# A change to a kernel

A Trainium2 kernel in raw Bass. Each change is traced through the code before it is run; then its result is given, and at the end why.

## The inputs

From the reference program:

~~~python
kernel_name = 'mk_adaln_d2_jaxref_r4_1b90d4'
~~~

The reference program's inputs, by name, type and shape:

~~~text
L0_attn_x: float32 [2, 2048, 256]
L0_attn_ln_scale: float32 [256]
L0_attn_ln_bias: float32 [256]
L0_attn_wq: float32 [256, 256]
L0_attn_wk: float32 [256, 256]
L0_attn_wv: float32 [256, 256]
L0_ffn_ln_scale: float32 [256]
L0_ffn_ln_bias: float32 [256]
L0_ffn_gate_w: float32 [8, 256]
L0_ffn_Wg: float32 [8, 256, 512]
L0_ffn_Wu: float32 [8, 256, 512]
L0_ffn_Wd: float32 [8, 512, 256]
L0_ffn_sWg: float32 [256, 512]
L0_ffn_sWu: float32 [256, 512]
L0_ffn_sWd: float32 [512, 256]
L0_c: float32 [2, 256]
L0_wmod: float32 [256, 1536]
L1_attn_norm1_w: float32 [256]
L1_attn_norm2_w: float32 [256]
L1_attn_g_wq: float32 [256, 256]
L1_attn_g_kv_down: float32 [256, 64]
L1_attn_g_k_up: float32 [64, 64]
L1_attn_g_v_up: float32 [64, 64]
L1_attn_g_wo: float32 [256, 256]
L1_attn_l_wq: float32 [256, 256]
L1_attn_l_wk: float32 [256, 64]
L1_attn_l_wv: float32 [256, 64]
L1_attn_l_wo: float32 [256, 256]
L1_ffn_wf: float32 [256, 256]
L1_ffn_uf: float32 [256, 256]
L1_ffn_bf: float32 [256]
L1_ffn_wi: float32 [256, 256]
L1_ffn_ui: float32 [256, 256]
L1_ffn_bi: float32 [256]
L1_ffn_wc: float32 [256, 256]
L1_ffn_uc: float32 [256, 256]
L1_ffn_bc: float32 [256]
L1_ffn_wo: float32 [256, 256]
L1_ffn_uo: float32 [256, 256]
L1_ffn_bo: float32 [256]
L1_ffn_in_c: float32 [256]
L1_c: float32 [2, 256]
L1_wmod: float32 [256, 1536]
~~~

## The kernel

This version passes the check below. Parts that the changes do not touch are left out, as marked.

~~~python
from contextlib import ExitStack
import numpy as np
import concourse.bass as bass
from concourse import mybir
F32 = mybir.dt.float32
BF16 = mybir.dt.bfloat16
I32 = mybir.dt.int32
ACT = mybir.ActivationFunctionType
ALU = mybir.AluOpType
AX = mybir.AxisListType
P = 128
B, S, D = 2, 2048, 256
T = B * S
NT = T // P
TB = S // P
KT = D // P
H, HD = 16, 16
KVH = 4
GH = 4
G = B * H // GH
CH = 512
NC = S // CH
WIN = 64
VW = 32
Q_PARTS = (0, 0, 1, 1, 0, 2)
K_PARTS = (0, 1, 0, 1, 2, 0)
NP_ = len(Q_PARTS)
ROWS = NP_ * HD
SHIFT = 3
# ... lines 30 to 32 left out
        self.eng, self.sem, self.n = eng, sem, 0
# ... lines 34 to 40 left out
    def sb(self, name, shape, dt=F32):
        return self.ctx.enter_context(self.nc.sbuf_tensor(f"{self.tag}_{name}", shape, dt))
# ... lines 43 to 49 left out
    def sem(self, name):
        return self.ctx.enter_context(self.nc.semaphore(f"{self.tag}_{name}"))
# ... lines 52 to 55 left out
        sc = Scope(nc, ctx, tag)
# ... lines 57 to 118 left out
def token_stats(nc, step, b, src, eps, rms, work, asked):
    tiles = slice(b * TB, (b + 1) * TB)
    stats, mean, rstd, tmp, _ = (w[:, tiles] for w in work)
# ... lines 122 to 126 left out
    step(nc.vector.tensor_tensor(tmp, stats[:, :, 1], stats[:, :, 4], ALU.subtract))
# ... lines 128 to 134 left out
def norms(nc, tag, passes, loads=(), x_sum=None, last_sum=None, turned=None):
    with ExitStack() as ctx:
        sc = Scope(nc, ctx, tag)
        works = [tuple(sc.sb(f"{name}{p}", [P, NT] + more) for name, more in
                       (("stats", [6]), ("mean", []), ("rstd", []), ("tmp", []), ("offset", []))) for p in range(len(passes))]
        loaded, asked, rooted, ready, applied, dve, pooled, pool_own = (
            sc.sem(n) for n in ("loaded", "asked", "rooted", "ready", "applied", "dve", "pooled", "pool_own"))
        scaled, bank_ready, bank_copied = sc.sem("scaled"), sc.sem("bank_ready"), sc.sem("bank_copied")
        bank = [sc.ps(f"bank{i}", [P, KT, 2 * P]) for i in range(4)] if turned else []
# ... lines 144 to 147 left out
        def _(sp):
            for dst, source in loads:
                sp.dma_start(dst, source).then_inc(loaded, 16)
        @block.tensor
        def _(pe):
            if not turned:
                return
            src, ident = passes[-1][1], turned[1]
# ... lines 156 to 169 left out
        def _(act):
            for p, (src, dst, *_r) in enumerate(passes):
# ... lines 172 to 182 left out
            if turned:
                for n in range(NT // 2):
                    act.wait_ge(bank_ready, n + 1)
                    nc.scalar.activation(turned[0][:, :, 2 * n * P:2 * (n + 1) * P], bank[n % 4][:],
                                         ACT.Copy).then_inc(bank_copied, 1)
        @block.gpsimd
        def _(pool):
            step = Chain(pool, pool_own)
            if loads:
                pool.wait_ge(loaded, 16 * len(loads))
# ... lines 193 to 196 left out
            for p, (_, dst, _, _, factor, addend) in enumerate(passes):
                for b in range(B):
                    pool.wait_ge(applied, own * (B * p + b + 1))
                    on_rows(nc.gpsimd, step, b, True, dst, dst, factor, ALU.mult)
                    if addend is not None:
# ... lines 202 to 206 left out
        def scale_own(step, p, b):
# ... lines 208 to 210 left out
            if not rms:
                for n in range(tiles.start, tiles.stop):
                    last = nc.vector.scalar_tensor_tensor(dst[:, n, :], src[:, n, :], mean[:, n:n + 1], factor(b)[:, 0, :],
                                                          ALU.subtract, ALU.mult)
# ... lines 215 to 221 left out
        def _(v):
            step = Chain(v, dve)
            if loads:
                v.wait_ge(loaded, 16 * len(loads))
# ... lines 226 to 231 left out
            for p, (_, _, _, rms, _, _) in enumerate(passes):
# ... lines 233 to 253 left out
def row_load(row, source):
    return row[:], source.rearrange("(o n d) -> o n d", o=1, n=1).to_broadcast([P, 1, D])
def transpose_tokens(nc, tag, src, dst, ident):
    pairs = NT // 2
    with ExitStack() as ctx:
        sc = Scope(nc, ctx, tag)
        bank = [sc.ps(f"bank{i}", [P, KT, 2 * P]) for i in range(4)]
        turned, copied_act, copied_dve = (sc.sem(n) for n in ("turned", "copied_act", "copied_dve"))
        block = ctx.enter_context(nc.Block())
        @block.tensor
        def _(pe):
            for n in range(pairs):
# ... lines 266 to 271 left out
                last.then_inc(turned, 1)
# ... lines 273 to 275 left out
        def _(act):
            for n in range(0, pairs, 2):
                act.wait_ge(turned, n + 1)
                nc.scalar.activation(out(n), bank[n % 4][:], ACT.Copy).then_inc(copied_act, 1)
        @block.vector
        def _(v):
            for n in range(1, pairs, 2):
                v.wait_ge(turned, n + 1)
                nc.vector.tensor_copy(out(n), bank[n % 4][:]).then_inc(copied_dve, 1)
def split_and_store(nc, tag, jobs, make_chunk, loads):
    with ExitStack() as ctx:
        sc = Scope(nc, ctx, tag)
        bank = [sc.ps(f"bank{i}", [P, CH]) for i in range(8)]
        part = [[sc.sb(f"part{i}_{n}", [P, S], BF16) for n in range(3)] for i in range(2)]
        rest = [sc.sb(f"rest{i}", [P, CH]) for i in range(2)]
        made, high, rest1, mid, low = (sc.sem(n) for n in ("made", "high", "rest1", "mid", "low"))
        loaded = sc.sem("loaded")
        stored = [sc.sem(f"stored{i}") for i in range(2)]
        block = ctx.enter_context(nc.Block())
        chunks = [(n, job, c) for n, job in enumerate(jobs) for c in range(NC)]
        stores_before = [0] * len(jobs)
        for n in range(2, len(jobs)):
            stores_before[n] = stores_before[n - 2] + len(jobs[n - 2][2])
        @block.sync
        def _(sp):
            for out, source in loads:
                sp.dma_start(out, source).then_inc(loaded, 16)
            for n, (_, rows, stores) in enumerate(jobs):
                sp.wait_ge(low, NC * (n + 1))
                sp.wait_ge(mid, NC * (n + 1))
                sp.wait_ge(high, NC * (n + 1))
                for view, which in stores:
                    sp.dma_start(view, part[n % 2][which][0:rows, :]).then_inc(stored[n % 2], 16)
            for i in range(2):
                total = sum(len(job[2]) for job in jobs[i::2])
                if total:
                    sp.wait_ge(stored[i], 16 * total)
        @block.tensor
        def _(pe):
            if loads:
                pe.wait_ge(loaded, 16 * len(loads))
            for m, (n, job, c) in enumerate(chunks):
                if m >= 8:
                    pe.wait_ge(rest1, m - 8 + 1)
                make_chunk(job, c, bank[m % 8]).then_inc(made, 1)
        def middle(act, m):
            n, (_, rows, _s), c = chunks[m]
            act.wait_ge(rest1, m + 1)
            nc.scalar.activation(part[n % 2][1][0:rows, c * CH:(c + 1) * CH], rest[m % 2][0:rows, :],
                                 ACT.Copy).then_inc(mid, 1)
        @block.scalar
        def _(act):
            for m, (n, (_, rows, _s), c) in enumerate(chunks):
                cols = slice(c * CH, (c + 1) * CH)
                act.wait_ge(made, m + 1)
                if n >= 2 and c == 0:
                    act.wait_ge(stored[n % 2], 16 * stores_before[n])
                nc.scalar.activation(part[n % 2][0][0:rows, cols], bank[m % 8][0:rows, :], ACT.Copy).then_inc(high, 1)
                if m >= 1:
                    middle(act, m - 1)
            middle(act, len(chunks) - 1)
        def lowest(v, m):
            n, (_, rows, _s), c = chunks[m]
            cols = slice(c * CH, (c + 1) * CH)
            v.wait_ge(mid, m + 1)
            nc.vector.tensor_tensor(part[n % 2][2][0:rows, cols], rest[m % 2][0:rows, :],
                                    part[n % 2][1][0:rows, cols], ALU.subtract).then_inc(low, 1)
        @block.vector
        def _(v):
            for m, (n, (_, rows, _s), c) in enumerate(chunks):
                v.wait_ge(high, m + 1)
                if m >= 2:
                    v.wait_ge(low, m - 1)
                nc.vector.tensor_tensor(rest[m % 2][0:rows, :], bank[m % 8][0:rows, :],
                                        part[n % 2][0][0:rows, c * CH:(c + 1) * CH], ALU.subtract).then_inc(rest1, 1)
                if m >= 1:
                    lowest(v, m - 1)
            lowest(v, len(chunks) - 1)
def part_rows(scratch, first, rows):
    return [(scratch[n, first:first + rows, :], n) for n in range(3)]
def load_split(eng, dst, scratch, first, j0, j1, blocks, loaded):
    for block, n in enumerate(blocks):
        rows = scratch[n, bass.ds(first + j0 * HD, (j1 - j0) * HD), :]
        eng.dma_start(dst[block * HD:(block + 1) * HD, j0:j1, :],
# ... lines 360 to 388 stand in the diff
            with eng.Fori(0, G // 2 - 1) as pair:
                one(pair, 0, True)
# ... lines 391 to 436 stand in the diff
                    pool.wait_ge(pv_done, steps * (g - 1) + 2)
                nc.gpsimd.tensor_copy(v_st[i][:, :, :, 0:HD],
                                      values[:, bass.ds(g, 1), :, :].rearrange("p g i (j d) -> p (g i) j d", d=HD)).then_inc(v_ready, 1)
            one(0, 0)
            one(0, 1)
            with pool.Fori(1, G // 2) as pair:
                one(pair, 0)
                one(pair, 1)
        def scores(pe, i, c, kt, half):
# ... lines 446 to 527 stand in the diff
            with act.Fori(0, G) as g:
                with act.Fori(0, NC) as c:
                    for kt in range(TB):
                        s = steps * g + TB * c + kt
                        act.wait_ge(pv_done, s + 1)
                        for half in range(2):
                            act.wait_ge(scores_ready, 2 * s + half + 1)
                            nc.scalar.activation(prob[2 * (kt % 2) + half][:], score[half][:], ACT.Exp,
                                                 scale=scale).then_inc(exp_done, 1)
        @block.vector
# ... lines 538 to 587 stand in the diff
    for c in range(NC):
        per = CH // P
        for kt in range(per * (c + 1)):
            skip = max(0, kt - per * c) * P
            plan.append((c, c * CH + skip, CH - skip, kt, 0 if kt >= per * c else None))
    return plan
def window_plan():
    plan = []
    for qt in range(TB):
        plan.append((qt, qt * P, P, qt, 0))
        if qt:
            plan.append((qt, qt * P, WIN, qt - 1, P))
    return plan
def masked_attention(nc, tag, q_parts, k_parts, values, o_rows, mask, identb, plan, span, scale):
    steps = len(plan)
    spans = S // span
    with ExitStack() as ctx:
        sc = Scope(nc, ctx, tag)
        q_st = [sc.sb(f"q{i}", [ROWS, GH, S], BF16) for i in range(2)]
        k_st = [sc.sb(f"k{i}", [ROWS, S], BF16) for i in range(2)]
        v_st = [sc.sb(f"v{i}", [P, TB, VW]) for i in range(2)]
        prob = [sc.sb(f"prob{i}", [P, 2, CH]) for i in range(4)]
        o_sb = [sc.sb(f"o{i}", [P, S]) for i in range(2)]
        score = [sc.ps(f"score{i}", [P, 2, CH]) for i in range(3)]
        o_ps = [sc.ps(f"o_ps{i}", [P, CH]) for i in range(2)]
        loaded = [sc.sem(f"loaded{i}") for i in range(2)]
        o_stored = [sc.sem(f"o_stored{i}") for i in range(2)]
        v_ready, v_blank = sc.sem("v_ready"), sc.sem("v_blank")
        scores_ready, exp_done, pv_done, o_copied = (sc.sem(n) for n in ("scores_ready", "exp_done", "pv_done", "o_copied"))
        block = ctx.enter_context(nc.Block())
        first_of = {}
        last_of = {}
        for n, (c, *_r) in enumerate(plan):
            first_of.setdefault(c, n)
            last_of[c] = n
        jobs = 2 * steps
        def buffer_before(e):
            if e >= 3:
                return e - 3
            return max(x for x in range(jobs) if x % 3 == e) - jobs
        @block.sync
        def _(sp):
            def load_group(pair, i):
                g = 2 * pair + i
                for block_, n in enumerate(Q_PARTS):
                    sp.dma_start(q_st[i][block_ * HD:(block_ + 1) * HD, :, :],
                                 q_parts[n, bass.ds(g * GH * HD, GH * HD), :].rearrange("(j d) t -> d j t", d=HD)
                                 ).then_inc(loaded[i], 16)
                for block_, n in enumerate(K_PARTS):
                    sp.dma_start(k_st[i][block_ * HD:(block_ + 1) * HD, :],
                                 k_parts[n, bass.ds(g * HD, HD), :]).then_inc(loaded[i], 16)
            def store(pair, i):
                g = 2 * pair + i
                for c in range(spans):
                    sp.wait_ge(o_copied, spans * g + c + 3)
                    sp.dma_start(o_rows[bass.ds(g, 1), :, c * span:(c + 1) * span].rearrange("g p n -> (g p) n"),
                                 o_sb[i][:, c * span:(c + 1) * span]).then_inc(o_stored[i], 16)
            load_group(0, 0)
            load_group(0, 1)
            with sp.Fori(0, G // 2 - 1) as pair:
                for i in range(2):
                    store(pair, i)
                    load_group(pair + 1, i)
            for i in range(2):
                store(G // 2 - 1, i)
            for i in range(2):
                sp.wait_ge(o_stored[i], 16 * spans * (G // 2 + 1))
        @block.gpsimd
        def _(pool):
            for i in range(2):
                nc.gpsimd.memset(v_st[i][:], 0.0).then_inc(v_blank, 1)
                pool.wait_ge(v_blank, 2 * i + 1)
                nc.gpsimd.memset(v_st[i][:, :, HD:HD + 1], 1.0).then_inc(v_blank, 1)
            pool.wait_ge(v_blank, 4)
            def one(pair, i):
                g = 2 * pair + i
                if not isinstance(pair, int):
                    pool.wait_ge(pv_done, steps * (g - 1) + 2)
                nc.gpsimd.tensor_copy(v_st[i][:, :, 0:HD],
                                      values[:, bass.ds(g, 1), :, :].rearrange("p g i n -> p (g i) n")).then_inc(v_ready, 1)
            one(0, 0)
            one(0, 1)
            with pool.Fori(1, G // 2) as pair:
# ... lines 671 to 673 left out
        def _(pe):
            nc.tensor.sem_inc(exp_done, jobs)
            nc.tensor.sem_inc(pv_done, 2)
            nc.tensor.sem_inc(o_copied, 2)
            def scores(i, g, n):
                _, q0, w, kt, masked = plan[n]
                for half in range(2):
                    e = 2 * n + half
                    pe.wait_ge(exp_done, jobs * (g + 1) + buffer_before(e) + 1)
                    out = score[e % 3]
                    for j in range(2):
                        last = nc.tensor.matmul(out[:, j, 0:w], k_st[i][:, kt * P:(kt + 1) * P],
                                                q_st[i][:, 2 * half + j, q0:q0 + w], start=True, stop=True)
                    if masked is not None:
                        for j in range(2):
                            m = min(w, P)
                            last = nc.tensor.matmul(out[:, j, 0:m], identb[:], mask[:, masked:masked + m],
                                                    start=False, stop=True, skip_group_check=True)
                    last.then_inc(scores_ready, 1)
            with pe.Fori(0, G // 2) as pair:
                for i in range(2):
                    g = 2 * pair + i
                    pe.wait_ge(loaded[i], 16 * 2 * NP_ * (pair + 1))
                    scores(i, g, 0)
                    pe.wait_ge(v_ready, g + 1)
                    for n, (c, q0, w, kt, masked) in enumerate(plan):
                        if n + 1 < steps:
                            scores(i, g, n + 1)
                        if n == first_of[c]:
                            pe.wait_ge(o_copied, spans * g + c + 1)
                        pe.wait_ge(exp_done, jobs * (g + 1) + 2 * n + 2)
                        at = q0 - c * span
                        for head in range(GH):
                            last = nc.tensor.matmul(o_ps[c % 2][head * VW:(head + 1) * VW, at:at + w], v_st[i][:, kt, :],
                                                    prob[2 * (n % 2) + head // 2][:, head % 2, 0:w],
# ... lines 709 to 711 left out
        def _(act):
            nc.scalar.sem_inc(o_stored[0], 16 * spans)
            nc.scalar.sem_inc(o_stored[1], 16 * spans)
            with act.Fori(0, G // 2) as pair:
                for i in range(2):
                    g = 2 * pair + i
                    for n, (c, q0, w, kt, masked) in enumerate(plan):
                        act.wait_ge(pv_done, steps * g + n + 1)
                        for half in range(2):
                            e = 2 * n + half
                            act.wait_ge(scores_ready, jobs * g + e + 1)
                            nc.scalar.activation(prob[2 * (n % 2) + half][:, :, 0:w], score[e % 3][:, :, 0:w], ACT.Exp,
                                                 scale=scale).then_inc(exp_done, 1)
        @block.vector
        def _(v):
            with v.Fori(0, G // 2) as pair:
                for i in range(2):
                    g = 2 * pair + i
                    v.wait_ge(o_stored[i], 16 * spans * (pair + 1))
                    for c in range(spans):
                        v.wait_ge(pv_done, steps * g + last_of[c] + 1 + 2)
                        nc.vector.tensor_copy(o_sb[i][:, c * span:(c + 1) * span], o_ps[c % 2][:, 0:span]).then_inc(o_copied, 1)
def gather_heads(nc, tag, o_rows, att, ident):
    hg = H // GH
    with ExitStack() as ctx:
        sc = Scope(nc, ctx, tag)
        rows = [sc.sb(f"rows{b}", [P, hg, S]) for b in range(B)]
        inverse = [sc.sb(f"inverse{i}", [P, H, 1]) for i in range(2)]
        bank = [sc.ps(f"bank{i}", [P, H, VW]) for i in range(4)]
        loaded = [sc.sem(f"loaded{b}") for b in range(B)]
        turned, inverted, scaled = (sc.sem(n) for n in ("turned", "inverted", "scaled"))
        block = ctx.enter_context(nc.Block())
        @block.sync
        def _(sp):
            for b in range(B):
                sp.dma_start(rows[b][:], o_rows[b * hg:(b + 1) * hg].rearrange("g p t -> p g t")).then_inc(loaded[b], 16)
        @block.tensor
        def _(pe):
            for n in range(NT):
# ... lines 751 to 755 left out
                for g in range(hg):
                    last = nc.tensor.transpose(bank[n % 4][:, g * GH:(g + 1) * GH, :].rearrange("p h n -> p (h n)"),
                                               rows[b][:, g, i * P:(i + 1) * P], ident[:])
                last.then_inc(turned, 1)
        @block.vector
        def _(v):
            for n in range(NT + 1):
                if n < NT:
                    v.wait_ge(turned, n + 1)
                    if n >= 2:
                        v.wait_ge(scaled, n - 1)
                    nc.vector.reciprocal(inverse[n % 2][:], bank[n % 4][:, :, HD:HD + 1]).then_inc(inverted, 1)
                if n >= 1:
                    v.wait_ge(inverted, n)
                    nc.vector.tensor_tensor(att[:, n - 1, :].rearrange("p (h n) -> p h n", n=HD),
                                            bank[(n - 1) % 4][:, :, 0:HD],
                                            inverse[(n - 1) % 2][:].to_broadcast([P, H, HD]), ALU.mult).then_inc(scaled, 1)
def project_split(nc, tag, xt, scratches, w_sb, w_loads):
    jobs = []
    for which, scratch in enumerate(scratches):
        for b in range(B):
            for half in range(2):
                jobs.append(((which, b, half), P, part_rows(scratch, b * D + half * P, P)))
    def make_chunk(job, c, bank):
        (which, b, half), _, _ = job
        for k in range(KT):
            last = nc.tensor.matmul(bank[:], w_sb[which][:, k, half * P:(half + 1) * P],
                                    xt[:, k, b * S + c * CH:b * S + (c + 1) * CH], start=k == 0, stop=k == KT - 1)
        return last
    split_and_store(nc, tag, jobs, make_chunk, w_loads)
def token_projection(nc, tag, lhs, kparts, rhs, width, out_of, loads=()):
    with ExitStack() as ctx:
        sc = Scope(nc, ctx, tag)
        bank = [sc.ps(f"bank{i}", [P, CH]) for i in range(6)]
        loaded, made, copied_act, copied_dve = (sc.sem(n) for n in ("loaded", "made", "copied_act", "copied_dve"))
        block = ctx.enter_context(nc.Block())
        @block.sync
        def _(sp):
            for out, source in loads:
                sp.dma_start(out, source).then_inc(loaded, 16)
        @block.tensor
        def _(pe):
            if loads:
                pe.wait_ge(loaded, 16 * len(loads))
# ... lines 800 to 819 left out
QK = (H + KVH) * HD
ROPE_HEADS = 14
def rope_and_norm(nc, tag, qkv, tables):
    nh = H + KVH
    with ExitStack() as ctx:
        sc = Scope(nc, ctx, tag)
        cos, sin = sc.sb("cos", [P, TB, HD // 2]), sc.sb("sin", [P, TB, HD // 2])
        halves = sc.sb("halves", [P, 4, TB, nh, HD // 2])
        square = [halves[:, 2 * b:2 * b + 2].rearrange("p a i h n -> p (a i h n)")
                  .rearrange("p (i h n) -> p i h n", h=nh, n=HD) for b in range(B)]
        total = [sc.sb(f"total{b}", [P, TB, nh]) for b in range(B)]
        loaded, dve, pool_own, rotated_dve, rotated_pool, squared, asked, rooted, inverted, pooled = (
            sc.sem(n) for n in ("loaded", "dve", "pool_own", "rotated_dve", "rotated_pool", "squared", "asked", "rooted",
                                "inverted", "pooled"))
        block = ctx.enter_context(nc.Block())
        def qk(b, heads):
            return qkv[:, b * TB:(b + 1) * TB, 0:QK].rearrange("p i (h n) -> p i h n", n=HD)[:, :, heads, :]
        def rotate(eng, step, b, heads, rotated):
            x = qk(b, heads)
            n = heads.stop - heads.start
            half = [halves[:, i, :, heads, :] for i in range(4)]
            even, odd = x[:, :, :, 0::2], x[:, :, :, 1::2]
            c, s = (t[:].rearrange("p i (h n) -> p i h n", h=1).to_broadcast([P, TB, n, HD // 2]) for t in (cos, sin))
            eng.tensor_tensor(half[0], even, c, ALU.mult)
            eng.tensor_tensor(half[1], odd, s, ALU.mult)
            eng.tensor_tensor(half[2], even, s, ALU.mult)
            step(eng.tensor_tensor(half[3], odd, c, ALU.mult))
            step(eng.tensor_tensor(even, half[0], half[1], ALU.subtract))
            eng.tensor_tensor(odd, half[2], half[3], ALU.add).then_inc(rotated, 1)
        def divide(eng, b, heads):
            x = qk(b, heads)
            n = heads.stop - heads.start
            inverse = total[b][:, :, heads].rearrange("p i (h n) -> p i h n", n=1)
            return eng.tensor_tensor(x, x, inverse.to_broadcast([P, TB, n, HD]), ALU.mult)
        first, others = slice(0, ROPE_HEADS), slice(ROPE_HEADS, nh)
# ... lines 855 to 881 left out
        def _(v):
            step = Chain(v, dve)
            v.wait_ge(loaded, 32)
            for b in range(B):
                if b:
                    v.wait_ge(rotated_dve, b)
                rotate(nc.vector, step, b, first, rotated_dve)
            for b in range(B):
                v.wait_ge(squared, b + 1)
                step(nc.vector.tensor_reduce(total[b][:], square[b], AX.X, ALU.add))
                nc.vector.tensor_scalar(total[b][:], total[b][:], 1.0 / HD, 1e-6, ALU.mult, ALU.add).then_inc(asked, 1)
# ... lines 893 to 895 left out
                step(divide(nc.vector, b, first))
def split_heads(nc, tag, qkv, ident, q_parts, k_parts):
    jobs = []
    for b in range(B):
        for half in range(2):
# ... lines 901 to 903 left out
        (b, col, rows), _, _ = job
# ... lines 905 to 911 left out
        sc = Scope(nc, ctx, tag)
        bank = [sc.ps(f"bank{i}", [P, D]) for i in range(4)]
        loaded, made, added = (sc.sem(n) for n in ("loaded", "made", "added"))
# ... lines 915 to 933 left out
NE = 8
# ... lines 935 to 938 left out
SLOTS = TILES * P
# ... lines 940 to 942 left out
def route(nc, tag, xt, gate_cols, consts, weight, slot, expert_of, h, rows):
    ne = NT * NE
    with ExitStack() as ctx:
        sc = Scope(nc, ctx, tag)
        gate = sc.sb("gate", [P, KT, NE])
        before, ones, back, tiles = sc.sb("before", [P, P]), sc.sb("ones", [P, P]), sc.sb("back", [P, 1, NE]), sc.sb("tiles", [P, TILES, 1])
        prob, left, hot, taken, pos = (sc.sb(n, [P, NT, NE]) for n in ("prob", "left", "hot", "taken", "pos"))
        hots = [sc.sb(f"hots{i}", [P, NT, NE]) for i in range(2)]
        sums, best, first, total = (sc.sb(n, [P, NT, 1]) for n in ("sums", "best", "first", "total"))
# ... lines 952 to 954 left out
        count, count_i, ends, base = sc.sb("count", [P, NE]), sc.sb("count_i", [P, NE], I32), sc.sb("ends", [P, NE]), sc.sb("base", [P, 1, NE])
        owner = sc.sb("owner", [P, TILES, NE])
        owned = sc.sb("owned", [P, TILES])
        at = sc.sb("at", [P, NT])
        blank = sc.sb("blank", [P, 8, D])
        logits, inside, whole = (sc.ps(n, [P, NT, NE]) for n in ("logits", "inside", "whole"))
        loaded, dve, logits_ready, centred, exp_done, counted, ranks_ready, routed, blank_set, blanked, copied = (
            sc.sem(n) for n in ("loaded", "dve", "logits_ready", "centred", "exp_done", "counted", "ranks_ready",
# ... lines 963 to 966 left out
        def _(sp):
            sp.dma_start(gate[:], gate_cols).then_inc(loaded, 16)
            for dst, source in zip((before, ones, back, tiles), consts):
                sp.dma_start(dst[:], source).then_inc(loaded, 16)
            sp.wait_ge(blank_set, 1)
            for n in range(NT, TILES, 8):
                sp.dma_start(rows[n * P:(n + 8) * P, :].rearrange("(i p) d -> p i d", p=P), blank[:]).then_inc(blanked, 16)
            sp.dma_start(rows[0:T, :].rearrange("(i p) d -> p i d", p=P), h[:]).then_inc(copied, 16)
# ... lines 975 to 987 left out
        def _(act):
            act.wait_ge(centred, 1)
            nc.scalar.activation(prob[:], prob[:], ACT.Exp).then_inc(exp_done, 1)
        @block.vector
        def _(v):
# ... lines 993 to 1000 left out
            tt(prob[:], logits[:], per_expert(best[:]), ALU.subtract).then_inc(centred, 1)
            v.wait_ge(exp_done, 1)
# ... lines 1003 to 1054 left out
def experts(nc, tag, rows, results, expert_of, w_gate, w_up, w_down, ident):
    with ExitStack() as ctx:
        sc = Scope(nc, ctx, tag)
# ... lines 1058 to 1066 left out
        loaded = [sc.sem(f"loaded{i}") for i in range(2)]
# ... lines 1068 to 1072 left out
        def steps(eng, one):
# ... lines 1074 to 1082 left out
        def _(sp):
            def load(t, i):
                at_least(sp, x_turned, t - 1)
                sp.dma_start(x_sb[i][:], rows[bass.ds(t * P, P), :]).then_inc(loaded[i], 16)
            def store(t, i):
                sp.wait_ge(y_copied, t + 1)
                sp.dma_start(results[bass.ds(t * P, P), :], y_sb[i][:]).then_inc(stored[i], 16)
# ... lines 1090 to 1184 left out
        sc = Scope(nc, ctx, tag)
        acc = [sc.sb(f"acc{i}", [P, D]) for i in range(bufs)]
        picked = [[sc.sb(f"picked{i}_{n}", [P, D]) for n in range(2)] for i in range(bufs)]
        loaded = [sc.sem(f"loaded{i}") for i in range(bufs)]
# ... lines 1189 to 1216 left out
def recurrent_cell(nc, tag, xt, x, gate, w_dram, biases, c0_cols, ident, out):
    names = ("wf", "uf", "wi", "ui", "wc", "uc", "wo", "uo")
    with ExitStack() as ctx:
        sc = Scope(nc, ctx, tag)
# ... lines 1221 to 1231 left out
        loaded = [sc.sem(f"loaded{i}") for i in range(len(names))]
        small, start_ready, dve, bias0_ready = sc.sem("small"), sc.sem("start_ready"), sc.sem("dve"), sc.sem("bias0_ready")
        made, gated, mixed, h_done, turned, scaled, summed, stored = (
            sc.sem(n) for n in ("made", "gated", "mixed", "h_done", "turned", "scaled", "summed", "stored"))
# ... lines 1236 to 1255 left out
        def _(pe):
# ... lines 1257 to 1277 left out
            def turn(n):
                pe.wait_ge(h_done, KT * (n + 1))
                for q in range(2):
# ... lines 1281 to 1287 left out
                    last.then_inc(turned, 1)
            for n, (t, c) in enumerate(outs):
                for m in range(KT):
# ... lines 1291 to 1294 left out
                    pe.wait_ge(mixed, KT * (NC + c + 1))
# ... lines 1296 to 1321 left out
        def _(v):
# ... lines 1323 to 1338 left out
            for n, (t, c) in enumerate(outs):
                for q in range(2):
                    k = 2 * n + q
                    v.wait_ge(turned, k + 1)
# ... lines 1343 to 1350 left out
        sc = Scope(nc, ctx, "constants")
        masks_sb = sc.sb("masks_sb", [P, 2, P + WIN])
        loaded, cast = sc.sem("loaded"), sc.sem("cast")
# ... lines 1354 to 1369 left out
def adaln_layers(nc, i, out):
    q_parts = nc.dram_tensor("q_parts", (3, B * D, S), BF16).ap()
    k_parts = nc.dram_tensor("k_parts", (3, B * D, S), BF16).ap()
    k1_parts = nc.dram_tensor("k1_parts", (3, B * KVH * HD, S), BF16).ap()
    o_rows = nc.dram_tensor("o_rows", (G, P, S), F32).ap()
    rows = nc.dram_tensor("expert_rows", (SLOTS, D), F32).ap()
# ... lines 1376 to 1378 left out
    with ExitStack() as ctx:
# ... lines 1380 to 1392 left out
        with ExitStack() as stage:
            values = keep(stage, "values0", [P, G, TB, GH * HD])
            with ExitStack() as inner:
                xt = keep(inner, "xt0", [P, KT, T])
                with ExitStack() as normed:
                    h, hn = keep(normed, "h0", [P, NT, D]), keep(normed, "hn0", [P, NT, D])
                    row = [keep(normed, f"row0_{n}", [P, 1, D]) for n in range(2)]
                    norms(nc, "n0", [(x, h, 1e-5, False, mod_row(CA), mod_row(SA)), (h, hn, 1e-6, False, *weight_rows(row))],
                          loads=[(x[:], i["L0_attn_x"].rearrange("b (i p) d -> p (b i) d", p=P)),
# ... lines 1402 to 1413 left out
        with ExitStack() as stage:
# ... lines 1415 to 1417 left out
            with ExitStack() as inner:
                h = keep(inner, "h1", [P, NT, D])
                xt = keep(inner, "xt1", [P, KT, T])
                with ExitStack() as normed:
# ... lines 1422 to 1425 left out
                    norms(nc, "n1", [(x, h, 1e-5, False, mod_row(CB), mod_row(SB)), (h, att, 1e-5, False, *weight_rows(row))],
                          loads=[row_load(row[0], i["L0_ffn_ln_scale"]), row_load(row[1], i["L0_ffn_ln_bias"])],
# ... lines 1428 to 1439 left out
        with ExitStack() as stage:
# ... lines 1441 to 1449 left out
            norms(nc, "n4", [(x, hid, 1e-5, False, mod_row(CB), mod_row(SB))], x_sum=(x, mod_row(GA), hid),
                  turned=(xt, ident))
# ... lines 1452 to 1454 left out
def load_weights(nc, i, w_gate, w_up, w_down):
    with ExitStack() as ctx:
        loaded = ctx.enter_context(nc.semaphore("expert_weights_loaded"))
        block = ctx.enter_context(nc.Block())
        @block.sync
        def _(sp):
            for dst, routed, shared in ((w_gate, "Wg", "sWg"), (w_up, "Wu", "sWu"), (w_down, "Wd", "sWd")):
                for e in range(NE + 1):
                    source = i[f"L0_ffn_{routed}"][e] if e < NE else i[f"L0_ffn_{shared}"]
                    sp.dma_start(dst[:, :, e, :], source.rearrange("(k p) n -> p k n", p=P)).then_inc(loaded, 16)
            sp.wait_ge(loaded, 16 * 3 * (NE + 1))
def layer1_attention(nc, i, kind, before, hn, hid, ident, identb, mask, q_parts, k_parts, o_rows, plan, span):
    with ExitStack() as stage:
# ... lines 1468 to 1470 left out
        with ExitStack() as heads:
            qkv = keep(heads, "qkv", [P, NT, QK])
            with ExitStack() as inner:
                xt = keep(inner, "xt", [P, KT, T])
                row = keep(inner, "row", [P, 1, D])
                norms(nc, f"{kind}n", before + [(hid, hn, 1e-6, True, lambda b: row[:], None)],
                      loads=[row_load(row, i["L1_attn_norm1_w" if kind == "g" else "L1_attn_norm2_w"])], turned=(xt, ident))
# ... lines 1478 to 1508 left out
def latent_projection(nc, tag, xt, w_sb, latent, loads):
    width = KVH * HD
    with ExitStack() as ctx:
        sc = Scope(nc, ctx, tag)
        bank = [sc.ps(f"bank{n}", [P, CH]) for n in range(4)]
        loaded, made, copied = (sc.sem(n) for n in ("loaded", "made", "copied"))
        block = ctx.enter_context(nc.Block())
        @block.sync
        def _(sp):
            for out, source in loads:
                sp.dma_start(out, source).then_inc(loaded, 16)
        @block.tensor
        def _(pe):
            pe.wait_ge(loaded, 16 * len(loads))
# ... lines 1523 to 1538 left out
    both = np.stack([np.cos(angle), np.sin(angle)]).astype(np.float32)
    return np.ascontiguousarray(both.reshape(2, TB, P, HD // 2).transpose(0, 2, 1, 3))
def constants():
    eye = np.eye(P, dtype=np.float32)
    key, query = np.mgrid[0:P, 0:P]
    ahead = np.concatenate([query - key, (query - key)[:, 0:WIN] + P], axis=1)
# ... lines 1545 to 1580 left out
~~~

## The check

Each version is built for the chip and then run in the instruction-level simulator with its race detector on. The run must end, and the outputs must be finite and agree with the reference within bounds. A version can fail by a data race, a semaphore race, a deadlock, NaN or inf, wrong values, a read of memory that it has not written, or a refusal by the build. The simulator fills memory that was never written with NaN and refuses most reads of bytes that still belong to an earlier tile. The race detector takes semaphore waits and drains, with what follows from them, as order. Queue order serves between TensorE's matmuls and transposes, except in the row-tile case below; on another engine it does not order a compute instruction's write after an earlier compute instruction's read, whatever the distance. It also counts as data races, when nothing orders them, two engines on one PSUM bank and 32-partition quadrant, reads included; two matmuls from different row tiles of one tiling mode into one bank and quadrant; and two Pool instructions in which different Q7 cores both read or both write the same 16 partitions, the cores being counted from each operand's start partition. A wait on an engine's compute instruction covers its earlier compute instructions. Most reads of SBUF or PSUM bytes last written under another tensor's name are refused, padding included.

## Change 1, to the kernel above

~~~diff
--- before.py
+++ after.py
@@ -360,29 +360,32 @@
                       rows.rearrange("(j d) t -> d j t", d=HD)).then_inc(loaded, 16)
 def full_attention(nc, q_parts, k_parts, values, o_rows, identf, scale):
     steps = NC * TB
-    units = TB * 4
+    per = CH // P
+    units = GH * per * NC
+    turn_at = 4
+    uses = units + 1
+    ahead = 2
     with ExitStack() as ctx:
         sc = Scope(nc, ctx, "a0")
-        q_st = [sc.sb(f"q{i}", [ROWS + SHIFT, GH, S], BF16) for i in range(2)]
+        q_st = [sc.sb(f"q{i}", [ROWS + SHIFT, NC, GH, CH], BF16) for i in range(2)]
         k_st = [sc.sb(f"k{i}", [ROWS + SHIFT, GH, S], BF16) for i in range(2)]
         v_st = [sc.sb(f"v{i}", [P, TB, GH, VW]) for i in range(2)]
         prob = [sc.sb(f"prob{i}", [P, 2, CH]) for i in range(4)]
         o_sb = [sc.sb(f"o{i}", [P, S]) for i in range(2)]
         peak = sc.sb("peak", [P, units])
         top = sc.sb("top", [P, P])
-        shift = [sc.sb(f"shift{i}", [GH * TB, P], BF16) for i in range(3)]
-        left = [sc.sb(f"left{i}", [GH * TB, P]) for i in range(2)]
+        shift = [sc.sb(f"shift{i}", [GH * per, P], BF16) for i in range(3)]
+        left = [sc.sb(f"left{i}", [GH * per, P]) for i in range(2)]
         score = [sc.ps(f"score{i}", [P, 2, CH]) for i in range(2)]
         o_ps = sc.ps("o_ps", [P, CH])
         wide = [sc.ps(f"wide{i}", [P, CH]) for i in range(3)]
         first_loaded = [sc.sem(f"first_loaded{i}") for i in range(2)]
         rest_loaded = [sc.sem(f"rest_loaded{i}") for i in range(2)]
-        shift_loaded = [sc.sem(f"shift_loaded{i}") for i in range(2)]
         o_stored = [sc.sem(f"o_stored{i}") for i in range(2)]
         v_ready, v_blank, ones_set = (sc.sem(n) for n in ("v_ready", "v_blank", "ones_set"))
         scores_ready, exp_done, pv_done, o_copied = (sc.sem(n) for n in ("scores_ready", "exp_done", "pv_done", "o_copied"))
-        wide_ready, wide_used, top_ready, top_turned, shift_ready = (
-            sc.sem(n) for n in ("wide_ready", "wide_used", "top_ready", "top_turned", "shift_ready"))
+        wide_ready, wide_used, top_ready, shift_ready, shift_loaded = (
+            sc.sem(n) for n in ("wide_ready", "wide_used", "top_ready", "shift_ready", "shift_loaded"))
         dve = sc.sem("dve")
         block = ctx.enter_context(nc.Block())
         def groups(eng, one):
@@ -391,46 +394,59 @@
                 one(pair, 1, True)
             one(G // 2 - 1, 0, True)
             one(G // 2 - 1, 1, False)
-        def load_group(sp, pair, i):
-            rows = (2 * pair + i) * GH * HD
-            load_split(sp, q_st[i], q_parts, rows, 0, 1, Q_PARTS, first_loaded[i])
-            load_split(sp, k_st[i], k_parts, rows, 0, 1, K_PARTS, first_loaded[i])
-            load_split(sp, q_st[i], q_parts, rows, 1, GH, Q_PARTS, rest_loaded[i])
-            load_split(sp, k_st[i], k_parts, rows, 1, GH, K_PARTS, rest_loaded[i])
-        def load_shift(sp, g, i):
-            sp.wait_ge(shift_ready, g + 1)
+        def load_part(sp, i, group, j0, j1, loaded):
+            first = group * GH * HD + j0 * HD
+            for block_, n in enumerate(Q_PARTS):
+                for j in range(j0, j1):
+                    sp.dma_start(q_st[i][block_ * HD:(block_ + 1) * HD, :, j, :],
+                                 q_parts[n, bass.ds(first + (j - j0) * HD, HD), :].rearrange("d (c t) -> d c t", t=CH)
+                                 ).then_inc(loaded[i], 16)
+            for block_, n in enumerate(K_PARTS):
+                sp.dma_start(k_st[i][block_ * HD:(block_ + 1) * HD, j0:j1, :],
+                             k_parts[n, bass.ds(first, (j1 - j0) * HD), :].rearrange("(j d) t -> d j t", d=HD)
+                             ).then_inc(loaded[i], 16)
+        def loads(heads):
+            return 16 * NP_ * (heads + 1)
+        def load_group(sp, i, group):
+            load_part(sp, i, group, 0, 1, first_loaded)
+            load_part(sp, i, group, 1, GH, rest_loaded)
+        def load_shift(sp, m, i, c):
+            sp.wait_ge(shift_ready, m + 2)
             for n in range(SHIFT):
-                sp.dma_start(q_st[i][ROWS + n:ROWS + n + 1, :, :].rearrange("o j t -> o (j t)")
-                             .rearrange("o (a b) -> o a b", b=P), shift[n][:]).then_inc(shift_loaded[i], 16)
+                sp.dma_start(q_st[i][ROWS + n:ROWS + n + 1, bass.ds(c, 1), :, :].rearrange("o c j t -> o (c j t)")
+                             .rearrange("o (a b) -> o a b", b=P), shift[n][:]).then_inc(shift_loaded, 16)
         @block.sync
         def _(sp):
             load_group(sp, 0, 0)
-            load_group(sp, 0, 1)
-            load_shift(sp, 0, 0)
             def store(i, g, c):
                 sp.wait_ge(o_copied, NC * g + c + 2)
-                sp.dma_start(o_rows[bass.ds(g, 1), :, bass.ds(c * CH, CH)].rearrange("g p n -> (g p) n"),
-                             o_sb[i][:, bass.ds(c * CH, CH)]).then_inc(o_stored[i], 16)
+                sp.dma_start(o_rows[bass.ds(g, 1), :, bass.ds(c * CH, CH)]
+                             .rearrange("g p n -> (g p) n"), o_sb[i][:, bass.ds(c * CH, CH)]).then_inc(o_stored[i], 16)
             def one(pair, i, more):
                 g = 2 * pair + i
+                m = NC * g
+                if more:
+                    sp.wait_ge(exp_done, 2 * steps * g + 2)
+                    load_group(sp, 1 - i, g + 1)
                 with sp.Fori(0, NC - 1) as c:
+                    load_shift(sp, m + c + 1, i, c + 1)
                     store(i, g, c)
                 if more:
-                    load_shift(sp, g + 1, 1 - i)
-                if more and not isinstance(pair, int):
-                    sp.wait_ge(scores_ready, 2 * steps * (g + 1))
-                    load_group(sp, pair + 1, i)
+                    load_shift(sp, m + NC, 1 - i, 0)
                 store(i, g, NC - 1)
+            load_shift(sp, 0, 0, 0)
             groups(sp, one)
             for i in range(2):
                 sp.wait_ge(o_stored[i], 16 * NC * (G // 2 + 1))
         @block.gpsimd
         def _(pool):
             for i in range(2):
+                nc.gpsimd.memset(k_st[i][ROWS:ROWS + SHIFT, :, :], 1.0).then_inc(ones_set, 1)
+                pool.wait_ge(ones_set, i + 1)
                 nc.gpsimd.memset(v_st[i][:], 0.0).then_inc(v_blank, 1)
                 pool.wait_ge(v_blank, 2 * i + 1)
                 nc.gpsimd.memset(v_st[i][:, :, :, HD:HD + 1], 1.0).then_inc(v_blank, 1)
-            pool.wait_ge(v_blank, 4)
+                pool.wait_ge(v_blank, 2 * i + 2)
             def one(pair, i):
                 g = 2 * pair + i
                 if not isinstance(pair, int):
@@ -446,82 +462,77 @@
             for j in range(2):
                 head = 2 * half + j
                 last = nc.tensor.matmul(score[half][:, j, :], k_st[i][:, head, kt * P:(kt + 1) * P],
-                                        q_st[i][:, head, bass.ds(c * CH, CH)], start=True, stop=True)
+                                        q_st[i][:, bass.ds(c, 1), head, :].rearrange("p c t -> p (c t)"), start=True, stop=True)
             last.then_inc(scores_ready, 1)
-        def wide_unit(pe, i, g, head, v):
-            base = (g * GH + head) * units
-            pe.wait_ge(wide_used, base + (v + 1 if v >= 3 else (3, 1, 2)[v]))
-            qt, n = v // 4, v % 4
-            q_flat = q_st[i][0:ROWS, :, :].rearrange("p j t -> p (j t)")
-            k_flat = k_st[i][0:ROWS, :, :].rearrange("p j t -> p (j t)")
-            nc.tensor.matmul(wide[v % 3][:], q_flat[:, bass.ds(head * S + qt * P, P)],
-                             k_flat[:, bass.ds(head * S + n * CH, CH)], start=True, stop=True).then_inc(wide_ready, 1)
-        loads = 16 * 2 * NP_
-        def turn_top(pe, g):
-            pe.wait_ge(top_ready, GH * (g + 1))
-            nc.tensor.transpose(wide[0][:, 0:P], top[:], identf[:]).then_inc(top_turned, 1)
+        def await_wide_bank(pe, r, x):
+            pe.wait_ge(wide_used, uses * r + (x + 1 if x >= 3 else (2, 3, 1)[x]))
+        def wide_use(pe, r, i, c, x):
+            if x == turn_at:
+                turn_top(pe, r, x)
+                return
+            u = x - (x > turn_at)
+            head, qt, n = u // (per * NC), u // NC % per, u % NC
+            await_wide_bank(pe, r, x)
+            q_flat = q_st[i][0:ROWS, :, :, :].rearrange("p c j t -> p (c j t)")
+            nc.tensor.matmul(wide[x % 3][:], q_flat[:, bass.ds(c * (GH * CH) + (head * CH + qt * P), P)],
+                             k_st[i][0:ROWS, head, n * CH:(n + 1) * CH], start=True, stop=True).then_inc(wide_ready, 1)
+        def turn_top(pe, r, x):
+            pe.wait_ge(top_ready, r + 1)
+            await_wide_bank(pe, r, x)
+            nc.tensor.transpose(wide[x % 3][:, 0:P], top[:], identf[:]).then_inc(wide_ready, 1)
         @block.tensor
         def _(pe):
             nc.tensor.sem_inc(exp_done, 2)
             nc.tensor.sem_inc(pv_done, 2)
             nc.tensor.sem_inc(o_copied, 1)
             nc.tensor.sem_inc(wide_used, 3)
-            pe.wait_ge(first_loaded[0], loads)
-            with pe.Fori(0, GH) as head:
-                for v in range(units):
-                    wide_unit(pe, 0, 0, head, v)
-                    if v == units // 2:
-                        pe.wait_ge(rest_loaded[0], loads)
-            turn_top(pe, 0)
-            pe.wait_ge(ones_set, 3)
-            pe.wait_ge(shift_loaded[0], 16 * SHIFT)
+            pe.wait_ge(first_loaded[0], loads(1))
+            with pe.Fori(0, ahead) as r:
+                for x in range(uses):
+                    if x == units // GH + 1:
+                        pe.wait_ge(rest_loaded[0], loads(GH - 1))
+                    wide_use(pe, r, 0, r, x)
+            pe.wait_ge(ones_set, 2)
+            pe.wait_ge(shift_loaded, 16 * SHIFT)
             for half in range(2):
                 scores(pe, 0, 0, 0, half)
-            def chunk(pair, i, c, more, wide_at):
+            def chunk(pair, i, c, source, following):
                 g = 2 * pair + i
-                last_chunk = isinstance(c, int)
-                unit = 0
+                m = NC * g + c
+                x = 0
                 for kt in range(TB):
                     s = steps * g + TB * c + kt
-                    if more and wide_at[kt] and not unit:
-                        pe.wait_ge(shift_ready, g + 1)
-                        pe.wait_ge(first_loaded[1 - i], loads * (pair + i + 1))
-                    if kt + 1 == TB and last_chunk and more:
-                        pe.wait_ge(shift_loaded[1 - i], 16 * SHIFT * (pair + i + 1))
-                    parts = (min(wide_at[kt], 1), int(wide_at[kt] > 1), max(wide_at[kt] - 2, 0))
-                    for half, wide_units in enumerate(parts):
-                        if more:
-                            for _ in range(wide_units):
-                                wide_unit(pe, 1 - i, g + 1, c, unit)
-                                unit += 1
-                        if half < 2 and (kt + 1 < TB or not last_chunk or more):
+                    if kt + 1 == TB and following:
+                        pe.wait_ge(shift_loaded, 16 * SHIFT * (m + 2))
+                    for half, wide_units in enumerate((1, 1, 2)):
+                        for _ in range(wide_units + (kt == 1 and half == 0) if source else 0):
+                            wide_use(pe, m + ahead, source[0], source[1], x)
+                            x += 1
+                        if half < 2 and (kt + 1 < TB or following):
                             pe.wait_ge(exp_done, 2 * (s + 1) + half + 1)
                             if kt + 1 < TB:
                                 scores(pe, i, c, kt + 1, half)
-                            elif not last_chunk:
-                                scores(pe, i, c + 1, 0, half)
                             else:
-                                scores(pe, 1 - i, 0, 0, half)
-                    if more and last_chunk and kt == turn_at:
-                        turn_top(pe, g + 1)
-                    if more and not last_chunk and kt == TB - 1:
-                        pe.wait_ge(rest_loaded[1 - i], loads * (pair + i + 1))
+                                scores(pe, following[0], following[1], 0, half)
+                    if isinstance(m, int) and m + ahead == NC * G and kt == 0:
+                        turn_top(pe, m + ahead, 0)
                     if kt == 0:
                         pe.wait_ge(v_ready, g + 1)
-                        pe.wait_ge(o_copied, NC * g + c + 1)
+                        pe.wait_ge(o_copied, m + 1)
                     pe.wait_ge(exp_done, 2 * s + 4)
                     for head in range(GH):
                         last = nc.tensor.matmul(o_ps[head * VW:(head + 1) * VW, :], v_st[i][:, kt, head, :],
                                                 prob[2 * (kt % 2) + head // 2][:, head % 2, :],
                                                 start=kt == 0, stop=kt == TB - 1)
                     last.then_inc(pv_done, 1)
-            early = [4] * 16
-            late = [5] * 12 + [4] + [0] * 3
-            turn_at = 13
             def one(pair, i, more):
-                with pe.Fori(0, NC - 1) as c:
-                    chunk(pair, i, c, more, early)
-                chunk(pair, i, NC - 1, more, late)
+                with pe.Fori(0, NC - ahead) as c:
+                    chunk(pair, i, c, (i, c + ahead), (i, c + 1))
+                if more:
+                    pe.wait_ge(first_loaded[1 - i], loads(1) * (pair + i + 1))
+                    pe.wait_ge(rest_loaded[1 - i], loads(GH - 1) * (pair + i + 1))
+                chunk(pair, i, NC - 2, (1 - i, 0) if more else None, (i, NC - 1))
+                chunk(pair, i, NC - 1, (1 - i, 1) if more else None, (1 - i, 0) if more else None)
             groups(pe, one)
         @block.scalar
         def _(act):
@@ -538,50 +549,51 @@
         def _(v):
             nc.vector.sem_inc(o_stored[0], 16 * NC)
             nc.vector.sem_inc(o_stored[1], 16 * NC)
-            for i in range(2):
-                nc.vector.memset(k_st[i][ROWS:ROWS + SHIFT, :, :], 1.0).then_inc(ones_set, 1)
-            nc.vector.memset(top[:], 0.0).then_inc(ones_set, 1)
-            v.wait_ge(ones_set, 3)
-            def maxima(g, head):
-                base = (g * GH + head) * units
-                for u in range(units):
-                    v.wait_ge(wide_ready, base + u + 1)
-                    nc.vector.tensor_reduce(peak[:, u:u + 1], wide[u % 3][:], AX.X, ALU.max).then_inc(wide_used, 1)
-                v.wait_ge(wide_used, base + units + 3)
-                nc.vector.tensor_reduce(top[:, bass.ds(head * TB, TB)], peak[:].rearrange("p (a n) -> p a n", n=4), AX.X,
+            nc.vector.memset(top[:], 0.0).then_inc(top_ready, 1)
+            def shifts(r, x):
+                v.wait_ge(wide_ready, uses * r + x + 1)
+                turned = wide[x % 3][0:GH * per, 0:P]
+                nc.vector.tensor_copy(shift[0][:], turned).then_inc(dve, 1)
+                v.wait_ge(dve, 3 * r + 1)
+                nc.vector.tensor_tensor(left[0][:], turned, shift[0][:], ALU.subtract).then_inc(wide_used, 1)
+                v.wait_ge(wide_used, uses * r + x + 4)
+                nc.vector.tensor_copy(shift[1][:], left[0][:]).then_inc(dve, 1)
+                v.wait_ge(dve, 3 * r + 2)
+                nc.vector.tensor_tensor(left[1][:], left[0][:], shift[1][:], ALU.subtract).then_inc(dve, 1)
+                v.wait_ge(dve, 3 * r + 3)
+                nc.vector.tensor_copy(shift[2][:], left[1][:]).then_inc(shift_ready, 1)
+                v.wait_ge(shift_ready, r + 1)
+            def maxima(r, shift_read):
+                for x in range(uses):
+                    if x == turn_at:
+                        if shift_read is not None:
+                            v.wait_ge(shift_loaded, 16 * SHIFT * shift_read)
+                        shifts(r, x)
+                    else:
+                        u = x - (x > turn_at)
+                        v.wait_ge(wide_ready, uses * r + x + 1)
+                        nc.vector.tensor_reduce(peak[:, u:u + 1], wide[x % 3][:], AX.X, ALU.max).then_inc(wide_used, 1)
+                v.wait_ge(wide_used, uses * (r + 1) + 3)
+                nc.vector.tensor_reduce(top[:, 0:GH * per], peak[:].rearrange("p (a n) -> p a n", n=NC), AX.X,
                                         ALU.max, negate=True).then_inc(top_ready, 1)
-                v.wait_ge(top_ready, g * GH + head + 1)
-            def shifts(g):
-                v.wait_ge(top_turned, g + 1)
-                turned = wide[0][0:GH * TB, 0:P]
-                nc.vector.tensor_copy(shift[0][:], turned).then_inc(dve, 1)
-                v.wait_ge(dve, 4 * g + 1)
-                nc.vector.tensor_tensor(left[0][:], turned, shift[0][:], ALU.subtract).then_inc(dve, 1)
-                v.wait_ge(dve, 4 * g + 2)
-                nc.vector.tensor_copy(shift[1][:], left[0][:]).then_inc(dve, 1)
-                v.wait_ge(dve, 4 * g + 3)
-                nc.vector.tensor_tensor(left[1][:], left[0][:], shift[1][:], ALU.subtract).then_inc(dve, 1)
-                v.wait_ge(dve, 4 * g + 4)
-                nc.vector.tensor_copy(shift[2][:], left[1][:]).then_inc(shift_ready, 1)
+                v.wait_ge(top_ready, r + 2)
             def copy_out(pair, i, c):
                 g = 2 * pair + i
                 v.wait_ge(o_stored[i], 16 * NC * (pair + 1))
                 v.wait_ge(pv_done, steps * g + TB * (c + 1) + 2)
                 nc.vector.tensor_copy(o_sb[i][:, bass.ds(c * CH, CH)], o_ps[:]).then_inc(o_copied, 1)
-            with v.Fori(0, GH) as head:
-                maxima(0, head)
-            shifts(0)
+            for r in range(ahead):
+                maxima(r, None)
             def one(pair, i, more):
-                g = 2 * pair + i
-                with v.Fori(0, NC - 1) as c:
-                    if more:
-                        maxima(g + 1, c)
+                m = NC * (2 * pair + i)
+                with v.Fori(0, NC if more else NC - ahead) as c:
+                    maxima(m + c + ahead, m + c + 1)
                     copy_out(pair, i, c)
-                if more:
-                    maxima(g + 1, NC - 1)
-                    v.wait_ge(shift_loaded[i], 16 * SHIFT * (pair + 1))
-                    shifts(g + 1)
-                copy_out(pair, i, NC - 1)
+                if not more:
+                    v.wait_ge(shift_loaded, 16 * SHIFT * (NC * G - 1))
+                    shifts(NC * G, 0)
+                    copy_out(pair, i, NC - 2)
+                    copy_out(pair, i, NC - 1)
             groups(v, one)
 def causal_plan():
     plan = []
~~~

### Trace

1. The hunks in order.
- Constants: `per`=4, `units`=4·4·4=64, `turn_at`=4, `uses`=65, `ahead`=2.
- Buffers: `q_st` becomes [99, NC, GH, CH] (same bytes). `shift`/`left` shrink to 16 rows.
- Semaphores: one `shift_loaded` replaces two, and `top_turned` goes.
- SP: `load_part`, `loads(heads)`, and `load_shift(m, i, c)` per chunk. Group loads now come one group ahead.
- Pool takes over the `k_st` ones memset.
- PE: `wide_use`, `turn_top` as one of 65 bank uses, and a new `chunk` schedule two chunks ahead.
- DVE: `shifts(r, x)`, `maxima(r, shift_read)`, and a final `shifts(NC*G, 0)`.

2. Allocation. Tile sizes do not grow. PSUM is 2·2 score banks + `o_ps` + 3 wide = 8, as before.

3. Group loads. The first part is 6 q + 6 k DMAs, and `loads(1)`=16·6·2 agrees. The rest is 18 q + 6 k = 24, and `loads(3)`=16·6·4 agrees. For i=0 the wait factor `pair + i + 1` names the (pair+1)th load of buffer 1. For i=1 it names the (pair+2)th load of buffer 0, group 2(pair+1). Both are right. Each destination `[16, 4, 512]` matches its source `d c t`.

4. May group g+1 overwrite q/k of group g−1? SP waits `exp_done, 2 * steps * g + 2`. The initial 2 plus 128 per group means every exp through group g−1 has ended. Each exp waited on `scores_ready`, and that covers earlier PE instructions, including the wide matmuls of g−1. For g=0 the value 2 comes from PE's own `sem_inc`, and buffer 1 has no earlier reader. Ordered.

5. Pool memsets. `k_st[i][ROWS:ROWS + SHIFT]` starts at partition 96, so by operand-relative counting core 0 writes partitions that core 6 writes in the `v_st` memset. Is anything between them? `pool.wait_ge(ones_set, i + 1)` follows the first, and `2 * i + 1` and `2 * i + 2` on `v_blank` separate the rest, including `k_st[1]` from `v_st[0]`. The Trainium skill's GPSIMD page asks for exactly such a wait between cores. PE's `ones_set, 2` covers both memsets.

6. Wide-bank rotation. 65 mod 3 = 2. At the start of round r, bank 0 was last used by x=63, bank 1 by x=64 and bank 2 by x=62. With the initial 3, those complete at 65r+2, 65r+3 and 65r+1, matching `(2, 3, 1)[x]`. For x≥3, use x−3 ends at 65r+x+1, which agrees. Every use increments `wide_used` once: a reduce, or the `left[0]` subtraction, which is the second and last PSUM read in `shifts`. At x=7, PE waits 65r+8 = 3+5 uses, so bank 1 is free after the turn.

7. Top and shift pipeline. The memset sets `top_ready`=1, and `maxima(r)` makes it r+2. `turn_top(r)` waits r+1, so it turns the maxima of round r−1 (zeros for r=0). `shifts(r)` therefore makes the shift of chunk r−1 and raises `shift_ready` to r+1. `load_shift(m)` waits m+2, meaning `shifts(m+1)` is done. Correct. Does `maxima(r)` rewrite `top` while PE reads it? `shifts` waited `wide_ready` of that transpose first. `peak` is read after `uses*(r+1)+3` and rewritten after `top_ready, r + 2`.

8. DVE chains. `dve` gets three increments per round, waited at 3r+1, 3r+2 and 3r+3. `wide_used` uses·r+x+4 is the count just after use x. The closing `shift_ready, r + 1` orders reuse of `left[1]`. Operands are legal: one PSUM input, with bf16 written only to SBUF.

9. Shift overwrites. Round r overwrites data loaded as m=r−2, so it needs 48(r−1). The call `maxima(m + c + ahead, m + c + 1)` gives r−1. Rounds 0 and 1 need none, since the product of `shifts(0)` is never loaded.

10. Can the single `shift_loaded` be met by a wrong mix? Load k+1 waits for `shifts(k+2)`, which waits 48(k+1), that is, loads 0..k in full. Only one load's three DMAs are ever in flight, so each multiple of 48 is unambiguous.

11. Shift rows in `q_st`. `load_shift(m+NC, 1-i, 0)` overwrites rows last read by scores of g−1. SP waited for those exps at the start of `one`. In the last group, buffer 1's readers were group 5, waited for at g=6. Closed.

12. Chunk counts. Each kt makes 1+1+2 uses, plus one at kt=1, giving 65. The turn x=4 is first at kt=1. The conditional expression gives 0 when `source` is None. A middle trip, M=5: PE makes round 7 and waits 48·7 at kt=15 (loads 0..6). Load 6 needs `shifts(7)`, done at x=4 of this same round, which needs 48·6, already there. SP issues `load_shift` before `store(c)`, so no cycle arises. DVE reaches `maxima(7)` after `copy_out(4)`, whose PV matmuls PE already issued.

13. Group boundary, M=4g−1: round 4g+1 uses the next buffer, whose loads were issued at the start of group g−1 and awaited before chunk NC−2. `load_shift(m + NC)` precedes the last store. No cycle.

14. The prologue: round 0 reads head 0 under `first_loaded[0]`. x=17 is u=16, the first unit of head 1, behind `rest_loaded[0]`. SP's `load_shift(0,0,0)` needs `shifts(1)`, from prologue round 1.

15. The tail: G=8, 32 chunks. The last group makes rounds 30 and 31 in its Fori. Chunk 30 has integer m, and 30+2=32, so `turn_top(pe, 32, 0)` runs once, after waiting `top_ready` 33. The other chunks with integer m, 26, 27 and 31, do not match. DVE does `copy_out` of 29, then `shifts(32, 0)` after 48·31 (loads 0..30). SP loads 31 at `shift_ready` 33, and PE at chunk 30 waits 48·32. Then come copies 30 and 31. It ends.

16. Values. `peak` u=head·16+qt·4+n reduces over n into `top` column head·4+qt. The turned row a goes to offset a·128 of (j t), which is head·512+qt·128. The q offset `c*2048 + head*512 + qt*128` agrees. Rows 96–98 pair with ones in k. Each query still gets its own negative maximum.

17. Does `q_st[i][:, bass.ds(c, 1), head, :].rearrange("p c t -> p (c t)")` build? The merged c has count 1, with step 2048 against t's 512. With one element in c no address is skipped, so the view is a plain 512-run. Whether the builder accepts it is not printed. This is the only residual doubt.

18. Weighing. No ordering, count or layout fault was found. The riskiest new access is the DMA out of `shift` against the next `shifts` write, closed by `v.wait_ge(shift_loaded, 16 * SHIFT * shift_read)`. Next is the early group load, closed by SP's `exp_done` wait. The forecast is that the version should pass.

Verdict before the run: it passes the check (chance of passing: 83 in 100).

### Result

The version passed the check.

## Why change 1 passed

A near version failed with a data race:

~~~text
RaceCondition: Serialization hazard (Pool instruction with Q7 core 6 writing SBUF partitions 96-111 then Pool instruction with Q7 core 0 writing SBUF partitions 96-111): the earlier instruction is Pool instruction #20 and engine Pool is only synchronized with Pool instructions through #19 when the current instruction issues; two Q7 cores both reading, or both writing, the same 16 SBUF partitions at the same time can corrupt data and hang the Pool engine (seen on trn2 hardware). Make the Pool engine wait for the earlier instruction's completion before it issues the current one.
Earlier instruction:
[cut]
~~~

From that version to this one:

~~~diff
--- before.py
+++ after.py
@@ -447,5 +447,5 @@
                 pool.wait_ge(v_blank, 2 * i + 1)
                 nc.gpsimd.memset(v_st[i][:, :, :, HD:HD + 1], 1.0).then_inc(v_blank, 1)
-            pool.wait_ge(v_blank, 4)
+                pool.wait_ge(v_blank, 2 * i + 2)
             def one(pair, i):
                 g = 2 * pair + i
~~~

The place where the change could most easily have broken is the Pool prologue. It moves the ones memset of `k_st[i][ROWS:ROWS + SHIFT, :, :]` from VectorE to Pool. That operand starts at partition 96, so core 0 serves partitions 96-98, while in the full-height `v_st` memsets core 6 serves 96-111.

At i=0 the order is: `k_st[0]` on core 0, `pool.wait_ge(ones_set, 1)`, `v_st[0]` zeros, `v_blank` 1, `v_st[0]` ones. At i=1 comes `k_st[1]`, again on core 0. Between the two, `pool.wait_ge(v_blank, 2 * i + 2)` at the end of the i=0 pass waits for 2.

The near version has no such wait inside the loop, only `pool.wait_ge(v_blank, 4)` after it, so `k_st[1]` issues with the `v_st[0]` ones memset not waited for. The message fits: core 6 then core 0, Pool instruction #20, synchronised through #19. By position #20 is likely that ones memset. At i=1 the moved wait still gives 4.

The rule, no two Pool instructions with different cores writing the same 16 partitions without a wait or an explicit drain between them, comes from the check and the message, which reports it seen on trn2 hardware. Before the change Pool wrote only `v_st` there and VectorE set the ones, so the late wait was enough.

The trace in hindsight. The forecast was right. Step 5 decided it: it counted core 0 against core 6 and named the `2 * i + 2` wait as what parts `k_st[1]` from `v_st[0]`, which is the near version's fault.

Step 5 is false in one sentence: the page "asks for exactly such a wait". The GPSIMD page asks for a wait when a Pool instruction reads partitions that another core wrote. Here both instructions write, in different tensors, and the rule is the check's.

The pass settles step 17's doubt: the builder accepts the `bass.ds(c, 1)` view. Recounted and found right: 65 uses, the 2, 3, 1 bank waits, the 48-per-load shift counts and the `top_ready` 33 tail.

To carry over. When a memset on a few partitions moves to Pool, count the Q7 cores from its start partition and look for a wait or an explicit drain between it and every other Pool instruction in which a different core writes the same 16 partitions, across loop trips too.
